# A change to a kernel

A Trainium2 kernel in raw Bass. Each change is traced through the code before it is run; then its result is given, and at the end why.

## The inputs

The reference program's inputs, by name, type and shape:

~~~text
r_x: float32 [1024, 2048]
ids: int32 [1024, 4]
tbl_0: float32 [1000000, 4]
tbl_1: float32 [10000, 4]
tbl_2: float32 [10000, 4]
tbl_3: float32 [100000, 4]
W_top1: float32 [2560, 512]
b_top1: float32 [512]
W_top2: float32 [512, 256]
b_top2: float32 [256]
W_top3: float32 [256, 1]
L0_rec_er_W1: float32 [2048, 2048]
L0_rec_er_b1: float32 [2048]
L0_rec_er_g1: float32 [2048]
L0_rec_er_be1: float32 [2048]
L0_rec_er_W2: float32 [2048, 2048]
L0_rec_er_b2: float32 [2048]
L0_rec_ei_W1: float32 [2048, 2048]
L0_rec_ei_b1: float32 [2048]
L0_rec_ei_g1: float32 [2048]
L0_rec_ei_be1: float32 [2048]
L0_rec_ei_W2: float32 [2048, 2048]
L0_rec_ei_b2: float32 [2048]
L0_rec_Wq_r: float32 [512, 512]
L0_rec_bq_r: float32 [512]
L0_rec_Wq_i: float32 [512, 512]
L0_rec_bq_i: float32 [512]
L0_rec_Wk_r: float32 [512, 512]
L0_rec_bk_r: float32 [512]
L0_rec_Wk_i: float32 [512, 512]
L0_rec_bk_i: float32 [512]
L0_rec_Wv_r: float32 [512, 512]
L0_rec_bv_r: float32 [512]
L0_rec_Wv_i: float32 [512, 512]
L0_rec_bv_i: float32 [512]
L0_rec_Wo_r: float32 [512, 512]
L0_rec_bo_r: float32 [512]
L0_rec_Wo_i: float32 [512, 512]
L0_rec_bo_i: float32 [512]
L0_rec_int_Wr: float32 [4, 512, 512]
L0_rec_int_Wi: float32 [4, 512, 512]
L0_rec_meas_Mr: float32 [512, 512]
L0_rec_meas_Mi: float32 [512, 512]
L0_rec_post_W: float32 [512, 512]
L0_rec_post_b: float32 [512]
L0_rec_post_g: float32 [512]
L0_rec_post_be: float32 [512]
~~~

## The kernel

This version passes the check below. Parts that the changes do not touch are left out, as marked.

~~~python
from contextlib import ExitStack
import concourse.bass as bass
import concourse.mybir as mybir
F32 = mybir.dt.float32
F32R = mybir.dt.float32r
BF16 = mybir.dt.bfloat16
U32 = mybir.dt.uint32
ACT = mybir.ActivationFunctionType
ALU = mybir.AluOpType
AX = mybir.AxisListType
P = 128
TOK = 1024
IN, HID, D, N, OUT = 2048, 2048, 512, 4, 512
# ... lines 14 to 18 left out
W = 512
# ... lines 20 to 24 left out
KD = D // P
CHUNKS_A = 2 * HID // W + 1
MT = N * D // P
RAW = 4
SPL = 4
TR = 8
# ... lines 31 to 36 left out
PC_ATT, PC_INT, PC_TOP = 0, 8 * KD, 8 * KD + 2 * N * KD
N_TOP = 2 * KD + KD + KD + KD // 2
NPIECE = PC_TOP + N_TOP
# ... lines 40 to 45 left out
class Stage:
    def __init__(self, nc, tag):
        self.nc, self.tag, self.ctx, self.sems = nc, tag, ExitStack(), []
    def sb(self, name, shape, dt=F32):
        return self.ctx.enter_context(self.nc.sbuf_tensor(f"{self.tag}_{name}", shape, dt))
    def align(self, to):
        at = -(-(PARTITION - self.nc.sbuf_bytes_remaining) // 32) * 32
        if at % to:
            self.sb(f"pad{at}", [P, (to - at % to) // 4])
    def sem(self, name):
        made = self.ctx.enter_context(self.nc.semaphore(f"{self.tag}_{name}"))
        self.sems.append(made)
        return made
def phase_first_layers(nc, g):
# ... lines 60 to 62 left out
    with s.ctx:
# ... lines 64 to 66 left out
        wraw = s.sb("wraw", [P, RAW, W])
        whi = s.sb("whi", [P, SPL, W], F32R)
        wlo = s.sb("wlo", [P, SPL, W], F32R)
        bias = s.sb("bias", [P, CHUNKS_A * W])
        hst = s.sb("hst", [P, TT, W])
# ... lines 72 to 75 left out
        w_loaded = [s.sem(f"w_loaded{i}") for i in range(RAW)]
# ... lines 77 to 81 left out
        w_split = s.sem("w_split")
# ... lines 83 to 86 left out
        g.spent = [zeroed, made, cols_in, x_hi, x_split, w_hi, w_split, w_used, bank_full, bank_read, stats_done]
# ... lines 88 to 90 left out
        def _(sp):
            def load_w(c, k):
                sp.wait_ge(w_split, c * KI + (k + 1))
                sp.dma_start(wraw[:, k % RAW, :], g.w_first[c, k]).then_inc(w_loaded[k % RAW], 16)
# ... lines 95 to 99 left out
            with sp.Fori(1, CHUNKS_A) as c:
# ... lines 101 to 104 left out
        def _(pool):
# ... lines 106 to 127 left out
            with pool.Fori(0, CHUNKS_A - 1) as c:
# ... lines 129 to 137 left out
        def _(act):
            def w_high(c, k):
                act.wait_ge(w_loaded[k % RAW], c * (16 * KI // RAW) + 16 * (k // RAW + 1))
# ... lines 141 to 148 left out
                act.activation(whi[:, k % SPL, :], wraw[:, k % RAW, :], ACT.Copy).then_inc(w_hi, 1)
            for k in range(KI):
                act.wait_ge(x_loaded[k % XRAW], 16 * (k // XRAW + 1))
                act.activation(xhi[:, k, :], xraw[:, k % XRAW, :], ACT.Copy).then_inc(x_hi, 1)
                w_high(0, k)
            with act.Fori(1, CHUNKS_A - 1) as c:
# ... lines 155 to 162 left out
        def _(dve):
            def w_low(c, k):
                dve.wait_ge(w_hi, c * KI + (k + 1))
                dve.tensor_tensor(wlo[:, k % SPL, :], wraw[:, k % RAW, :], whi[:, k % SPL, :].bitcast(F32),
                                  ALU.subtract).then_inc(w_split, 1)
            def evacuate(c):
                for t in range(TT):
# ... lines 170 to 172 left out
                    dve.tensor_tensor(hst[:, t, :], g.ps[:, t, :], bias[:, bass.ts(c, W)],
                                      ALU.add).then_inc(bank_read, 1)
            def statistics(c):
                for t in range(TT):
                    dve.wait_ge(bank_read, c * TT + (TT + t + 1))
                    dve.bn_stats(g.stats[:, bass.ds(c * TT + t, 1), :], hst[:, t, :]).then_inc(stats_done, 1)
            dve.sem_inc(w_split, RAW)
            for k in range(KI):
                dve.wait_ge(x_hi, k + 1)
                dve.tensor_tensor(xlo[:, k, :], xraw[:, k % XRAW, :], xhi[:, k, :].bitcast(F32),
                                  ALU.subtract).then_inc(x_split, 1)
# ... lines 184 to 190 left out
            with dve.Fori(1, CHUNKS_A - 1) as c:
# ... lines 192 to 197 left out
            for k in range(AHEAD, KI):
# ... lines 199 to 209 left out
                if k in (10, 12):
                    j = (k - 10) // 2
                    dve.wait_ge(g.h_loaded[j], 16)
                    for t in range(TT):
                        m = dve.tensor_scalar(hl[:, j, t, :], hl[:, j, t, :], g.mv[:, t, 0:1], g.rstd[:, t:t + 1],
                                              ALU.subtract, ALU.mult)
# ... lines 216 to 218 left out
        def _(pe):
            pe.sem_inc(bank_read, TT)
            with pe.Fori(0, CHUNKS_A) as c:
                for k in range(KI):
                    pe.wait_ge(x_split, k + 1)
                    pe.wait_ge(w_split, c * KI + (RAW + k + 1))
                    for t in range(TT):
                        if k == 0:
                            pe.wait_ge(bank_read, c * TT + (t + 1))
                        m = split3(pe.matmul, g.ps[:, t, :], xhi[:, k, t * P:(t + 1) * P], xlo[:, k, t * P:(t + 1) * P],
                                   whi[:, k % SPL, :], wlo[:, k % SPL, :], k == 0, k == KI - 1)
# ... lines 230 to 233 left out
def phase_second_layers(nc, g):
    s = Stage(nc, "b")
    CH, ST = 8, 8
    HW = 256
    AHEAD = 3
    with s.ctx:
        ghi, glo = (t[:, :, :].rearrange("p (k a) w -> p k (a w)", a=2) for t in (g.hi, g.lo))
        s.align(512)
        wraw = s.sb("wraw", [P, RAW, W])
        whi = s.sb("whi", [P, SPL, 2, 256], F32R)
        wlo = s.sb("wlo", [P, SPL, 2, 256], F32R)
        hl = g.xraw[:, :, :].rearrange("p (a b) (c f) -> p a (b c) f", a=2, c=4)
        gf = s.sb("gf", [P, 2, TOK])
        shi = s.sb("shi", [P, 2, W // GB, 2, GB], F32R)
# ... lines 248 to 253 stand in the diff
        w_split = s.sem("w_split")
        w_used = s.sem("w_used")
        h_loaded, h_normed = g.h_loaded, g.h_normed
        turned = s.sem("turned")
        gelu_done = s.sem("gelu_done")
        g_hi = s.sem("g_hi")
        g_split = s.sem("g_split")
        acc_full = s.sem("acc_full")
        s_hi = s.sem("s_hi")
# ... lines 263 to 276 stand in the diff
                if i >= TR:
                    sp.wait_ge(g.w_split, i - TR + 1)
                sp.dma_start(g.wraw[:, i, :], g.w_pieces[i]).then_inc(g.w_loaded[i % TR], 16)
        @block.gpsimd
        def _(pool):
            def load_h(br, j):
                pool.wait_ge(turned, br * KI + (2 * j + 2))
                src = g.h_scr[br * 4 + j // 2, :, :, (j % 2) * HW:(j % 2) * HW + HW]
                pool.dma_start(hl[:, j % 2, :, :], src.rearrange("t p f -> p t f")).then_inc(h_loaded[j % 2], 16)
            for old in g.spent:
                pool.sem_clear(old)
            for br in range(2):
                for j in range(2, ST):
                    load_h(br, j)
# ... lines 291 to 293 left out
                with pool.Fori(0, KD) as k:
                    for pair in range(2):
                        for half in range(2):
                            for h, t, done, sent in ((0, shi, s_hi, st_hi), (1, slo, s_split, st_lo)):
                                pool.wait_ge(done, br * (4 * CH) + k * 8 + (4 * pair + 2 * half + 2 + 4 * h))
                                dst = g.s_scr.rearrange(
                                        "e h c p k n b -> p e h c k (n b)")[
                                    :, br:br + 1, h, half * (W // GB):(half + 1) * (W // GB), bass.ds(k, 1),
# ... lines 302 to 305 left out
            for half in range(2):
                pool.wait_ge(st_hi[half], 16 * 2 * CH)
                pool.wait_ge(st_lo[half], 16 * 2 * CH)
        @block.scalar
        def _(act):
            def w_high(c, j):
                act.wait_ge(w_loaded[j % RAW], c * (16 * ST // RAW) + 16 * (j // RAW + 1))
                if j >= SPL:
                    act.wait_ge(w_used, c * (ST - 1) + (j - SPL + 1))
                elif zeroth(c):
                    pass
                elif j < SPL - 1:
                    act.wait_ge(w_used, c * (ST - 1) - (SPL - 2 - j))
                else:
                    act.wait_ge(acc_full, c * 4)
                act.activation(whi[:, j % SPL, :, :].rearrange("p a n -> p (a n)"), wraw[:, j % RAW, :],
                               ACT.Copy).then_inc(w_hi, 1)
            def s_high(br, c):
                for b in range(4):
                    cc = br * CH + c
                    act.wait_ge(acc_full, cc * 4 + (b + 1))
                    act.wait_ge(st_hi[b // 2], cc * 16)
# ... lines 328 to 337 stand in the diff
            def gelu(br, k):
                act.wait_ge(turned, br * KI + (4 + k + 1))
                act.wait_ge(g_split, br * KI + (k + 1))
                act.activation(gf[:, k % 2, :], g.ps[:, 2 * (k % 2):2 * (k % 2) + 2, :].rearrange("p a n -> p (a n)"),
                               ACT.Gelu, bias=gain_shift(br, 1, k),
                               scale=gain_shift(br, 0, k)).then_inc(gelu_done, 1)
            for br in range(2):
                for j in range(ST):
                    w_high(br * CH, j)
                    for k in (2 * j, 2 * j + 1):
                        if j > 0 or br == 0:
                            gelu(br, k)
                        elif k == 0:
                            act.wait_ge(acc_full, CH * 4)
                        act.wait_ge(gelu_done, br * KI + (2 + k + 1))
                        act.activation(ghi[:, k, :], gf[:, k % 2, :], ACT.Copy).then_inc(g_hi, 1)
                for j in range(AHEAD):
                    w_high(br * CH + 1, j)
                s_high(br, 0)
# ... lines 357 to 362 stand in the diff
                for j in range(AHEAD, ST):
                    w_high(br * CH + (CH - 1), j)
                if br == 1:
                    next_high(16)
                else:
                    gelu(1, 0)
                    gelu(1, 1)
                s_high(br, CH - 1)
        @block.vector
        def _(dve):
            def w_low(c, j):
                dve.wait_ge(w_hi, c * ST + (j + 1))
# ... lines 375 to 380 stand in the diff
                    dve.tensor_tensor(g.lo[:, i, :], g.wraw[:, i, :], g.hi[:, i, :].bitcast(F32),
                                      ALU.subtract).then_inc(g.w_split, 1)
            def chunk_bias(cc):
                dve.tensor_copy(b2[:, :], g.cols[:, bass.ds(cc * 2 + COL_B2, 2)]).then_inc(b2_ready, 1)
            def s_low(br, c):
                chunk_bias(br * CH + c)
                dve.wait_ge(b2_ready, br * CH + (c + 1))
                for b in range(4):
                    cc = br * CH + c
                    dve.wait_ge(s_hi, cc * 4 + (b + 1))
                    dve.wait_ge(st_lo[b // 2], cc * 16)
                    dve.scalar_tensor_tensor(out=slo[:, b // 2, :, b % 2, :],
                                             in0=acc[b].rearrange("p (g b) -> p g b", b=GB),
                                             scalar=b2[:, b % 2:b % 2 + 1],
                                             in1=shi[:, b // 2, :, b % 2, :].bitcast(F32), op0=ALU.add,
                                             op1=ALU.subtract).then_inc(s_split, 1)
            def normalise(br, j):
                dve.wait_ge(h_loaded[j % 2], br * (16 * ST // 2) + 16 * (j // 2 + 1))
                for t in range(TT):
                    i = br * TT + t
                    m = dve.tensor_scalar(hl[:, j % 2, t, :], hl[:, j % 2, t, :], mv[:, i, 0:1], rstd[:, i:i + 1],
                                          ALU.subtract, ALU.mult)
                m.then_inc(h_normed, 1)
# ... lines 404 to 409 stand in the diff
                    if 2 <= j + 1 < ST:
                        normalise(br, j + 1)
                    for k in (2 * j, 2 * j + 1):
                        dve.wait_ge(g_hi, br * KI + (k + 1))
                        dve.tensor_tensor(glo[:, k, :], gf[:, k % 2, :], ghi[:, k, :].bitcast(F32),
                                          ALU.subtract).then_inc(g_split, 1)
                for j in range(AHEAD):
                    w_low(br * CH + 1, j)
                if br == 0:
                    for t in range(TT):
                        dve.wait_ge(g.h_stored[t], 16 * CHUNKS_A)
                s_low(br, 0)
# ... lines 422 to 427 stand in the diff
                for j in range(AHEAD, ST):
                    w_low(br * CH + (CH - 1), j)
                    if br == 0 and j < AHEAD + 2:
                        normalise(1, j - AHEAD)
                if br == 1:
                    next_low(16)
                s_low(br, CH - 1)
        @block.tensor
        def _(pe):
            def turn(br, k):
                pe.wait_ge(h_normed, br * ST + (k // 2 + 1))
                pe.wait_ge(gelu_done, br * KI + (k + 1))
                for t in range(TT):
                    m = pe.transpose(g.ps[:, 2 * (k % 2) + t // 4, (t % 4) * P:(t % 4 + 1) * P],
                                     hl[:, (k // 2) % 2, t, (k % 2) * P:(k % 2 + 1) * P], g.ident[:, :])
                m.then_inc(turned, 1)
            def multiply(cc, j, br=None):
                pe.wait_ge(w_split, cc * ST + (RAW + j + 1))
                if br is not None:
                    pe.wait_ge(g_split, br * KI + (2 + 2 * j + 2))
                for b in range(4):
# ... lines 449 to 451 left out
                    for i in range(2):
                        k = 2 * j + i
                        cols = slice(half * W, half * W + W)
                        mm = split3(pe.matmul, acc[b], whi[:, j % SPL, i, m * P:(m + 1) * P],
                                    wlo[:, j % SPL, i, m * P:(m + 1) * P], ghi[:, k, cols], glo[:, k, cols],
                                    k == 0, k == KI - 1)
                    if j == ST - 1:
                        mm.then_inc(acc_full, 1)
                if j < ST - 1:
                    mm.then_inc(w_used, 1)
            pe.sem_inc(turned, 4)
            pe.sem_inc(gelu_done, 2)
            for br in range(2):
# ... lines 465 to 467 left out
                for j in range(ST):
                    if j + 1 < ST:
                        turn(br, 2 * j + 2)
                        turn(br, 2 * j + 3)
                    multiply(br * CH, j, br)
                with pe.Fori(1, CH - 1) as c:
                    for j in range(ST):
                        multiply(br * CH + c, j)
                for j in range(ST):
                    multiply(br * CH + CH - 1, j)
# ... lines 478 to 480 left out
def phase_states(nc, g):
# ... lines 482 to 486 left out
    NP = 8 * KD
# ... lines 488 to 494 left out
    W_MR, W_MI, W_POST, W_T1, W_T2 = 0, KD, 2 * KD, 3 * KD, 4 * KD
    with s.ctx:
        ids, emb, k01 = g.ids_sb, g.emb, g.k01
        whi, wlo = g.hi, g.lo
        wraw = g.wraw
# ... lines 500 to 525 left out
        ef = s.sb("ef", [P, 12, W])
        sqi = s.sb("sqi", [P, 2, W])
        mag = s.sb("mag", [P, N, W])
        inv = s.sb("inv", [P, N, W])
        cs = s.sb("cs", [P, 2, N, W])
        zero = s.sb("zero", [P, N, W], BF16)
        zz = s.sb("zz", [P, W], BF16)
        tt = s.sb("tt", [P, 2, W])
        sqr = s.sb("sqr", [P, 2, W])
        sup = s.sb("sup", [P, 2, W])
        st = s.sb("st", [P, N * N])
        nrm = s.sb("nrm", [P, 3])
        ust = s.sb("ust", [P, 6])
        umv = s.sb("umv", [P, 2])
        usd = s.sb("usd", [P, 2])
        y = s.sb("y", [P, TT])
# ... lines 542 to 548 left out
        ahi, alo = whi[:, 24, :], wlo[:, 24, :]
        zhi, zlo = whi[:, 25, :], wlo[:, 25, :]
        rhi, rlo = whi[:, 26, :], wlo[:, 26, :]
        z = sqi[:, 0, :]
        yt, yj = sqi[:, 1, 0:TOP2], sqi[:, 1, TOP2:]
        def turned(t, x):
            w = 18 + 3 * (t % 2) + x
            return whi[:, w, :], wlo[:, w, :]
# ... lines 557 to 583 left out
        w_loaded, w_hi, w_split = g.w_loaded, g.w_hi, g.w_split
# ... lines 585 to 654 left out
        def blocks(eng, body):
            body(0, True)
            body(1, False)
            with eng.Fori(2, LAST_B) as b:
                body(b, False)
        def last(b):
            return isinstance(b, int) and b == LAST_B
        def pm(b, m):
            return (b_pm, b_q, b_k[:, 0, :], b_k[:, 1, :])[m] if last(b) else b_pm
        B_SUP, B_M, B_POST, B_TOP1, B_TOP2 = 0, 2, 4, 5, 6
        def done_units(t, n):
            return t * N + (N + n + 1)
        def p_of(i, j):
            return tt[:, 0, :]
        @block.sync
        def _(sp):
            def piece(i):
# ... lines 672 to 677 stand in the diff
                    sp.dma_start(sx[:, e, h, :, :, :].bitcast(F32).rearrange("p g k c -> p g (k c)"),
                                 src).then_inc(x_loaded[e], 16)
            def store_a(b):
                for m in range(KD):
                    sp.wait_ge(t_split, b * 8 + (2 * m + 2))
                    for e in range(2):
                        for h, t in enumerate((thi, tlo)):
                            dst = g.a_scr.rearrange("b n p v k t -> b v k p n t")[bass.ds(b, 1), 2 * e + h, m]
                            sp.dma_start(dst.rearrange("o p n t -> p (o n) t"), t[:, m % 2, e, :].bitcast(F32).rearrange(
                                "p (n t) -> p n t", n=N)).then_inc(a_stored[m % 2], 16)
            def reload(b):
                sp.wait_ge(projected, b * 8 + 8)
                for e in range(2):
                    sp.wait_ge(v_full, b * 4 + (2 * e + 2))
                    load_s(b + 1, e)
            for i in range(2):
                sp.sem_inc(a_stored[i], 64)
            load_s(0, 0)
            load_s(0, 1)
            for i in range(24, NP):
                piece(i)
# ... lines 699 to 702 left out
            with sp.Fori(2, LAST_B) as b:
                reload(b)
                store_a(b - 1)
            def load(t, n):
                if not zeroth(t) or n >= 2:
                    sp.wait_ge(multiplied, t * 8 + (2 * n - 2))
                for half in range(P // BT):
                    src = g.a_scr[bass.ds(t * (P // BT) + half, 1), n].rearrange("o p v k t -> p (o v k) t")
                    sp.dma_start(ax[:, n % 2, :, :, half * BT:(half + 1) * BT].bitcast(F32).rearrange(
                        "p v k t -> p (v k) t"), src).then_inc(a_loaded[n % 2], 16)
            def store(t):
                sp.wait_ge(scaled, t + 1)
                sp.dma_start(g.sup_scr[bass.ds(t, 1)].rearrange("o p a n -> p (o a n)"),
# ... lines 716 to 728 left out
            for i in range(NP, NP + 2 * KD):
                piece(i)
# ... lines 731 to 734 left out
            for i in range(NP + 2 * KD, NP + 4 * KD):
                piece(i)
            store_a(LAST_B)
            for i in range(NP + 4 * KD, NP + 6 * KD):
                piece(i)
            load(0, 2)
            sp.wait_ge(wo_full, LAST_B * 4 + 4)
            for i in range(NP + 6 * KD, 2 * NP):
                piece(i)
            load(0, 3)
            for n in range(N):
                load(1, n)
            with sp.Fori(2, LAST) as t:
                for n in range(N):
                    load(t, n)
# ... lines 750 to 771 stand in the diff
            sup_back(5)
            top_x(2)
            store(LAST)
            sup_back(6)
            top_x(3)
            sup_back(7)
            for t in range(4, TT):
                top_x(t)
            done = g.out.rearrange("(t p) o -> p (t o)", p=P)
            sp.wait_ge(y_done, LAST)
            sp.dma_start(done[:, 0:LAST], y[:, 0:LAST], allow_slow_non_contiguous=True).then_inc(out_done, 16)
            sp.wait_ge(y_done, TT)
            sp.dma_start(done[:, LAST:TT], y[:, LAST:TT], allow_slow_non_contiguous=True).then_inc(out_done, 16)
            sp.wait_ge(out_done, 32)
        @block.gpsimd
        def _(pool):
# ... lines 788 to 797 left out
            for t in range(TT):
                pool.wait_ge(projected, (t + 2) * 8 + 5)
                for f, tbl in enumerate((g.tbl_0, g.tbl_1, g.tbl_2, g.tbl_3)):
                    pool.indirect_dma_start(
                        out=emb[:, t, f * N:(f + 1) * N], out_offset=None, in_=tbl,
                        in_offset=bass.IndirectOffsetOnAxis(ap=ids[:, t, f:f + 1].bitcast(U32), axis=0)).then_inc(emb_in, 16)
            fold(0)
            with pool.Fori(1, TT) as t:
                fold(t)
        @block.scalar
        def _(act):
# ... lines 809 to 823 left out
            def pt_evac(b, m):
# ... lines 825 to 827 left out
                act.activation(ptl[:, m % 2, :], pm(b, m), ACT.Copy).then_inc(pt_read, 1)
# ... lines 829 to 838 left out
            def v_evac(b, i):
# ... lines 840 to 842 left out
                act.activation(v[:, i % 2, :, i // 2, :], b_val[i].rearrange("p (h d) -> p h d", h=H),
                               ACT.Copy).then_inc(v_read, 1)
# ... lines 845 to 861 left out
            def pieces(i0, i1):
                for i in range(i0, i1):
                    act.wait_ge(w_loaded[i % TR], 16 * (i // TR + 1))
                    act.activation(whi[:, i % NP, :], wraw[:, i % NP, :], ACT.Copy).then_inc(w_hi, 1)
            def block_body(b, first):
                q_evac(b, 0)
                for m in range(1, KD):
# ... lines 869 to 874 left out
                    if first and m == 1:
                        pieces(M_V * KD, M_O * KD)
                    if first and m == 3:
                        pieces(M_O * KD, NP)
# ... lines 879 to 894 left out
            def negate(t, n):
# ... lines 896 to 898 left out
                for h in range(2):
                    act.activation(ng[:, n % 2, h, :, :], f32(ax[:, n % 2, 2 + h, :, :]), ACT.Copy,
# ... lines 901 to 920 left out
            def strengths(t):
# ... lines 922 to 925 left out
                act.activation(st[:, :], emb[:, bass.ds(t, 1), :].rearrange("p o x -> p (o x)"), ACT.Copy).then_inc(st_in, 1)
# ... lines 927 to 943 left out
            def scale(t):
                act.wait_ge(len_inv, t + 1)
                act.activation(sup[:, :, :], sup[:, :, :], ACT.Copy, scale=nrm[:, 2:3]).then_inc(scaled, 1)
# ... lines 947 to 967 left out
            def sup_high(t):
                for x, sign in ((0, 1), (1, 1), (1, -1)):
# ... lines 970 to 973 left out
                    act.activation(hi, g.ps[:, B_SUP + x, :], ACT.Copy, scale=float(sign)).then_inc(s_hi, 1)
# ... lines 975 to 982 left out
            def amp_high(t):
# ... lines 984 to 986 left out
                act.activation(ahi, g.ps[:, B_POST, :], ACT.Copy).then_inc(a_hi, 1)
# ... lines 988 to 990 left out
            def gelu(t):
# ... lines 992 to 1003 left out
                act.activation(zhi, z, ACT.Copy).then_inc(z_hi, 1)
# ... lines 1005 to 1012 left out
            pieces(NP, NP + 2)
# ... lines 1014 to 1016 left out
            pieces(NP + 2, NP + 4)
# ... lines 1018 to 1023 left out
            pieces(NP + 4, NP + 2 * KD)
# ... lines 1025 to 1027 left out
            pieces(NP + 2 * KD, NP + 3 * KD)
            t_high(LAST_B, 2)
            t_high(LAST_B, 3)
            pieces(NP + 3 * KD, NP + 4 * KD)
            negate(0, 1)
            pieces(NP + 4 * KD, 2 * NP)
            act.wait_ge(k_made, 2)
            negate(0, 2)
            body(0, True)
            with act.Fori(1, LAST) as t:
                body(t, False)
            t = LAST
            squares(t, 0)
            magnitude(t, 0, 1)
# ... lines 1042 to 1050 stand in the diff
            seed(t)
            strengths(t)
            begin(t, 0, 1)
            length(t - 1)
            square_m(0, 0)
            begin(t, 0, 2)
# ... lines 1057 to 1063 stand in the diff
                if e == 4:
                    length(LAST)
                if e < TT:
                    square_m(e, 0)
                if e + 1 < TT:
                    sup_high(e + 1)
                if e - 1 < TT:
                    amp_high(e - 1)
                if 0 <= e - 2 < TT:
# ... lines 1073 to 1080 stand in the diff
                    square_m(e, 1)
                    amplitude(e)
                if e - 1 < TT:
                    deviation(e - 1)
        @block.vector
        def _(dve):
            def k_evac(b, m):
                if not isinstance(b, int) or 4 * b + m >= 2:
                    dve.wait_ge(scored, b * 8 + (2 * m - 2))
                dve.wait_ge(projected, b * 8 + (2 * m + 2))
                for h in range(2):
                    for e, part, at_half, sign in K_PARTS:
                        ins = dve.tensor_scalar(ks[half(at_half), m % 2, h, part, :], b_k[half(h), m % 2, e * C:(e + 1) * C],
                                                bcol(M_K + e, m, half(h)), float(sign), ALU.add, ALU.mult)
# ... lines 1095 to 1110 left out
            def shift(b):
# ... lines 1112 to 1117 left out
                dve.tensor_tensor(dif[:, :, :, :].rearrange("p k g n -> p (k g) n"),
                                  tmag[:, :, :, :].rearrange("p k g n -> p (k g) n"),
                                  top[:, :, :].rearrange("p k g -> p (k g)").unsqueeze(2).to_broadcast([P, KD * GH, N]),
                                  ALU.subtract).then_inc(dif_done, 1)
# ... lines 1122 to 1139 left out
            def o_low(b, m):
                dve.wait_ge(o_hi, b * 8 + (2 * m + 2))
                for e in range(2):
                    for h in range(2):
                        ins = dve.scalar_tensor_tensor(
                            out=olo[half(h), m, e, :], in0=pm(b, m)[half(e), h * C:(h + 1) * C],
                            scalar=bcol(M_V + e, m, half(h)), in1=ohi[half(h), m, e, :].bitcast(F32),
                            op0=ALU.add, op1=ALU.subtract)
                    ins.then_inc(o_split, 1)
            def t_low(b, m):
                dve.wait_ge(a_stored[m % 2], b * 128 + 64 * (m // 2 + 1))
                dve.wait_ge(t_hi, b * 8 + (2 * m + 2))
                for e in range(2):
                    for gr in range(NG):
                        ins = dve.scalar_tensor_tensor(
                            out=by_state(tlo[:, m % 2, e, :])[:, gr], in0=by_group(b_vo[:, m % 2, e * C:(e + 1) * C])[:, gr],
                            scalar=bcol(M_O + e, m), in1=by_state(thi[:, m % 2, e, :].bitcast(F32))[:, gr],
                            op0=ALU.add, op1=ALU.subtract)
                    ins.then_inc(t_split, 1)
            def pieces(i0, i1):
                for i in range(i0, i1):
                    dve.wait_ge(w_hi, i + 1)
                    dve.tensor_tensor(wlo[:, i % NP, :], wraw[:, i % NP, :], f32(whi[:, i % NP, :]),
                                      ALU.subtract).then_inc(w_split, 1)
            def block_body(b, first):
                k_evac(b, 0)
                for m in range(1, KD):
# ... lines 1167 to 1172 left out
                    if first and m == 1:
                        pieces(M_V * KD, M_O * KD)
                    if first and m == 3:
                        pieces(M_O * KD, NP)
# ... lines 1177 to 1300 left out
            def sup_low(t):
                for x, sign in ((0, 1), (1, 1), (1, -1)):
                    hi, lo = turned(t, x if sign > 0 else 2)
                    dve.wait_ge(s_hi, t * 3 + (1 if x == 0 else 3))
                    if sign > 0:
                        ins = dve.tensor_tensor(lo, g.ps[:, B_SUP + x, :], f32(hi), ALU.subtract)
                    else:
                        ins = dve.scalar_tensor_tensor(out=lo, in0=g.ps[:, B_SUP + x, :], scalar=-1.0, in1=f32(hi),
                                                       op0=ALU.mult, op1=ALU.subtract)
# ... lines 1310 to 1315 left out
            def amp_low(t):
                dve.wait_ge(a_hi, t + 1)
                dve.tensor_tensor(alo, g.ps[:, B_POST, :], f32(ahi), ALU.subtract).then_inc(a_split, 1)
            def normalise(t):
# ... lines 1320 to 1330 left out
                dve.tensor_scalar(u, u, umv[:, 0:1], usd[:, 1:2], ALU.subtract, ALU.mult).then_inc(u_ready, 1)
            def z_low(t):
                dve.wait_ge(z_hi, t + 1)
                dve.tensor_tensor(zlo, z, f32(zhi), ALU.subtract).then_inc(z_split, 1)
# ... lines 1335 to 1338 left out
            def r_low(t):
                dve.wait_ge(r_hi, t + 1)
                dve.scalar_tensor_tensor(out=rlo, in0=g.ps[:, B_TOP2, :], scalar=0.0, in1=f32(rhi),
                                         op0=ALU.max, op1=ALU.subtract).then_inc(r_split, 1)
# ... lines 1343 to 1352 left out
            pieces(NP, NP + 2)
# ... lines 1354 to 1356 left out
            pieces(NP + 2, NP + 4)
# ... lines 1358 to 1360 left out
            o_low(LAST_B, 2)
            o_low(LAST_B, 3)
            pieces(NP + 4, NP + 2 * KD)
            t_low(LAST_B, 0)
            t_low(LAST_B, 1)
            pieces(NP + 2 * KD, NP + 3 * KD)
            t_low(LAST_B, 2)
            t_low(LAST_B, 3)
            pieces(NP + 3 * KD, 2 * NP)
            for i in range(2):
                dve.wait_ge(a_stored[i], 64 * (2 * NB + 1))
            body(0, True)
            body(1, False)
            with dve.Fori(2, LAST) as t:
# ... lines 1375 to 1381 stand in the diff
            tile.unit_vector(2)
            tile.unit_vector(3)
            tile.pairs_02()
# ... lines 1385 to 1391 stand in the diff
                if e == 4:
                    inverse_length(LAST)
                if e + 1 < TT:
                    sup_low(e + 1)
                if e - 1 < TT:
                    amp_low(e - 1)
                if 0 <= e - 2 < TT:
                    z_low(e - 2)
# ... lines 1400 to 1406 stand in the diff
                if e < TT:
                    sum_m(e)
                if e - 1 < TT:
                    normalise(e - 1)
                if 0 <= e - 2 < TT:
                    add_rx(e - 2)
                if 0 <= e - 3 < TT:
                    output(e - 3)
                if e == 1:
                    tile.pairs_13()
                if e == 2:
                    tile.product()
        @block.tensor
        def _(pe):
            def project(b, m, i):
                pe.wait_ge(w_split, (M_Q, M_K)[i] * KD + 2 * KD)
# ... lines 1423 to 1431 left out
                for e in range(2):
                    pe.wait_ge(x_loaded[e], b * 32 + 32)
                    for k in range(KD):
                        w = ((M_Q, M_K)[i] + e) * KD + k
                        mm = split3(pe.matmul, out[:, e * C:(e + 1) * C], whi[:, w, m * P:(m + 1) * P],
                                    wlo[:, w, m * P:(m + 1) * P], sx[:, e, 0, :, k, :], sx[:, e, 1, :, k, :],
                                    k == 0, k == KD - 1)
                mm.then_inc(projected, 1)
            def values(b, i):
                pe.wait_ge(w_split, M_O * KD)
# ... lines 1442 to 1451 left out
                for k in range(KD):
                    w = (M_V + e) * KD + k
                    mm = split3(pe.matmul, b_val[i], sx[:, e, 0, gr, k, :], sx[:, e, 1, gr, k, :],
                                whi[:, w, :], wlo[:, w, :], k == 0, k == KD - 1)
# ... lines 1456 to 1488 left out
            def out_part(b, m, e, k0, k1):
                for k in range(k0, k1):
                    w = (M_O + e) * KD + k
                    mm = split3(pe.matmul, b_vo[:, m % 2, e * C:(e + 1) * C], whi[:, w, m * P:(m + 1) * P],
                                wlo[:, w, m * P:(m + 1) * P], ohi[:, k, e, :], olo[:, k, e, :],
                                k == 0, k == KD - 1)
                return mm
            def project_out(b, m):
                if m == 0:
                    pe.wait_ge(w_split, NP)
# ... lines 1499 to 1553 left out
            def vectors(t, n, first):
# ... lines 1555 to 1558 left out
                for part in range(2):
                    for x in range(2):
                        if part == 0 and x == 1:
                            pe.wait_ge(negated, t * 8 + (2 * n + 2))
                        for k in range(KD):
                            w = (2 * n + (x if part == 0 else 1 - x)) * KD + k
                            if part == 0 and first:
                                pe.wait_ge(w_split, NP + w + 1)
                            a = ax[:, n % 2, :, k, :]
                            hi, lo = ((a[:, 0], a[:, 1]), (ng[:, n % 2, 0, k, :], ng[:, n % 2, 1, k, :]) if part == 0
                                      else (a[:, 2], a[:, 3]))[x]
                            mm = split3(pe.matmul, g.ps[:, 2 * n + part, :], hi, lo, whi[:, w, :], wlo[:, w, :],
                                        x == 0 and k == 0, x == 1 and k == KD - 1)
                    mm.then_inc(multiplied, 1)
            def turn_sup(t):
                pe.wait_ge(sup_in[t % 2], 16 * (t // 2 + 1))
                if t == 0:
                    pe.wait_ge(unit, done_units(LAST, 0))
                else:
                    pe.wait_ge(s_split, t * 3)
                for part in range(2):
                    for k in range(KD):
# ... lines 1581 to 1587 stand in the diff
                else:
                    pe.wait_ge(m_squared, 2 * t - 1 + part)
                for i, (x, w) in enumerate(((0, W_MR), (2, W_MI)) if part == 0 else ((0, W_MI), (1, W_MR))):
                    hi, lo = turned(t, x)
                    for k in range(KD):
                        c = slice(k * P, (k + 1) * P)
                        mm = split3(pe.matmul, g.ps[:, B_M + part, :], hi[:, c], lo[:, c], whi[:, w + k, :], wlo[:, w + k, :],
                                    i == 0 and k == 0, i == 1 and k == KD - 1)
                mm.then_inc(measured, 1)
            def turn(src, bank, done):
                for k in range(KD):
                    mm = pe.transpose(g.ps[:, bank, k * P:(k + 1) * P], src[:, k * P:(k + 1) * P], g.ident[:, :])
                mm.then_inc(done, 1)
            def layer(bank, hi, lo, piece, done, width=W):
                for k in range(KD):
                    c = slice(k * P, (k + 1) * P)
                    if width == W:
                        wh, wl = whi[:, piece + k, :], wlo[:, piece + k, :]
                    else:
                        half = slice((k % 2) * width, (k % 2 + 1) * width)
                        wh, wl = whi[:, piece + k // 2, half], wlo[:, piece + k // 2, half]
                    mm = split3(pe.matmul, g.ps[:, bank, 0:width], hi[:, c], lo[:, c], wh, wl, k == 0, k == KD - 1)
                mm.then_inc(done, 1)
            def turn_amp(t):
                pe.wait_ge(amp_done, t + 1)
                if t == 0:
                    pe.wait_ge(unit, done_units(LAST, 2))
                else:
# ... lines 1616 to 1622 stand in the diff
                pe.wait_ge(u_ready, t + 1)
                if t == 0:
                    pe.wait_ge(unit, done_units(LAST, 2))
                else:
# ... lines 1627 to 1633 stand in the diff
                pe.wait_ge(t1_read, t + 1)
                if t == 0:
                    pe.wait_ge(unit, done_units(LAST, 3))
                else:
# ... lines 1638 to 1644 stand in the diff
            for n in range(N):
                vectors(0, n, True)
            with pe.Fori(1, TT) as t:
                for n in range(N):
                    vectors(t, n, False)
            turn_sup(0)
            for e in range(TT + 3):
                if e < TT:
                    measure(e, 0)
                if e + 1 < TT:
                    turn_sup(e + 1)
                if 0 <= e - 1 < TT:
                    turn_amp(e - 1)
                if 0 <= e - 2 < TT:
# ... lines 1659 to 1669 left out
def build(nc, g):
    with ExitStack() as ctx:
# ... lines 1672 to 1675 left out
        g.eps_ln = ctx.enter_context(nc.sbuf_tensor("eps_ln", [P, 1], F32))
        g.tiny = ctx.enter_context(nc.sbuf_tensor("tiny", [P, 1], F32))
        g.none = ctx.enter_context(nc.sbuf_tensor("none", [P, 1], F32))
        g.tiny_hd = ctx.enter_context(nc.sbuf_tensor("tiny_hd", [P, 1], F32))
        s = Stage(nc, "g")
        ctx.enter_context(s.ctx)
        g.ids_sb = s.sb("ids", [P, TT, N], mybir.dt.int32)
        g.emb = s.sb("emb", [P, TT, N * N])
        g.k01 = s.sb("k01", [P, 2])
        s.align(512)
        g.hi = s.sb("hi", [P, 2 * KI, W], F32R)
        with nc.sbuf_tensor("g_wraw", [P, 2 * KI, W], F32) as g.wraw:
            pass
        g.lo = s.sb("lo", [P, 2 * KI, W], F32R)
# ... lines 1690 to 1695 stand in the diff
            g.mv_done, g.std_done, g.rstd_done, g.h_normed = (
                s.sem(n) for n in ("mv_done", "std_done", "rstd_done", "h_normed"))
            g.h_loaded = [s.sem(f"h_loaded{i}") for i in range(2)]
            at = Stage(nc, "x")
            ctx2.enter_context(at.ctx)
            at.align(512)
            g.xraw = at.sb("raw", [P, 4, TOK])
            phase_first_layers(nc, g)
            phase_second_layers(nc, g)
        phase_states(nc, g)
class Tensors:
    pass
def layout(inputs):
    import numpy as np
# ... lines 1710 to 1719 left out
    out["w_second"] = np.concatenate(second)
# ... lines 1721 to 1727 left out
    pieces = []
    for n in ("Wq_r", "Wq_i", "Wk_r", "Wk_i", "Wv_r", "Wv_i", "Wo_r", "Wo_i"):
        pieces.append(e(n).T.reshape(KD, P, W))
    for n in range(N):
        for t in ("int_Wr", "int_Wi"):
            pieces.append(e(t)[n].T.reshape(KD, P, W))
    for n in ("meas_Mr", "meas_Mi", "post_W"):
        pieces.append(e(n).T.reshape(KD, P, W))
    pieces.append(a["W_top1"][:OUT].reshape(KD, P, W))
    pieces.append(a["W_top2"].reshape(2, 2, P, TOP2).transpose(0, 2, 1, 3).reshape(2, P, W))
    out["w_pieces"] = np.concatenate(pieces)
# ... lines 1739 to 1743 left out
def program(nc, arrays):
    def tensor(name):
        v = arrays[name]
        return nc.dram_tensor(name, v.shape, mybir.dt.from_np(v.dtype), kind="ExternalInput").ap()
    g = Tensors()
    g.x_t, g.w_first, g.row1 = tensor("x_t"), tensor("w_first"), tensor("row1")
    g.w_second, g.cols_in = tensor("w_second"), tensor("cols_in")
    g.w_pieces, g.row2, g.ids = tensor("w_pieces"), tensor("row2"), tensor("ids")
    g.tbl_0, g.tbl_1, g.tbl_2, g.tbl_3 = tensor("tbl_0"), tensor("tbl_1"), tensor("tbl_2"), tensor("tbl_3")
    g.out = nc.dram_tensor("out", (TOK, 1), F32, kind="ExternalOutput").ap()
    g.h_scr = nc.dram_tensor("h_scr", (CHUNKS_A, TT, P, W), F32, kind="Internal").ap()
    g.s_scr = nc.dram_tensor("s_scr", (2, 2, TOK // GB, P, KD, N, GB), F32, kind="Internal").ap()
    g.a_scr = nc.dram_tensor("a_scr", (TOK // BT, N, P, 4, KD, BT), F32, kind="Internal").ap()
    g.sup_scr = nc.dram_tensor("sup_scr", (TT, P, 2, D), F32, kind="Internal").ap()
# ... lines 1758 to 1767 left out
~~~

## The check

Each version is built for the chip and then run in the instruction-level simulator with its race detector on. The run must end, and the outputs must be finite and agree with the reference within bounds. A version can fail by a data race, a semaphore race, a deadlock, NaN or inf, wrong values, a read of memory that it has not written, or a refusal by the build. The simulator fills memory that was never written with NaN and refuses most reads of bytes that still belong to an earlier tile.

## Change 1, to the kernel above

~~~diff
--- before.py
+++ after.py
@@ -248,6 +248,12 @@
         slo = s.sb("slo", [P, 2, W // GB, 2, GB], F32R)
         mv, rstd = g.mv, g.rstd
         b2 = s.sb("b2", [P, 2])
+        praw = s.sb("praw", [P, W])
+        pnew = s.sb("pnew", [P, 2, W])
+        p_loaded = s.sem("p_loaded")
+        p_hi = s.sem("p_hi")
+        p_split = s.sem("p_split")
+        p_stored = s.sem("p_stored")
         b2_ready = s.sem("b2_ready")
         w_loaded = [s.sem(f"w_loaded{i}") for i in range(RAW)]
         w_hi = s.sem("w_hi")
@@ -263,14 +269,38 @@
         s_split = s.sem("s_split")
         st_hi = [s.sem(f"stored_hi{i}") for i in range(2)]
         st_lo = [s.sem(f"stored_lo{i}") for i in range(2)]
+        def first_top(br, c):
+            return (c - 1) * 2 if br == 0 else c + (2 * (CH - 2) - 1)
         block = s.ctx.enter_context(nc.Block())
         acc = [g.ps[:, 4 + i, :] for i in range(4)]
         @block.sync
         def _(sp):
-            with sp.Fori(0, 2 * CH) as c:
+            def ring(c, j):
+                sp.wait_ge(w_split, c * ST + (j + 1))
+                sp.dma_start(wraw[:, j % RAW, :], g.w_second[c, j]).then_inc(w_loaded[j % RAW], 16)
+            def top_load(p):
+                sp.wait_ge(p_split, p + 1)
+                sp.dma_start(praw[:, :], g.w_pieces[bass.ds(p + PC_TOP, 1)].rearrange("o p w -> p (o w)")).then_inc(p_loaded, 16)
+            def top_store(p):
+                sp.wait_ge(p_split, p + 2)
+                sp.dma_start(g.w_scr[bass.ds(p, 1)].rearrange("o p h w -> p (o h) w"), pnew[:, :, :]).then_inc(p_stored, 16)
+            for br in range(2):
                 for j in range(ST):
-                    sp.wait_ge(w_split, c * ST + (j + 1))
-                    sp.dma_start(wraw[:, j % RAW, :], g.w_second[c, j]).then_inc(w_loaded[j % RAW], 16)
+                    ring(br * CH, j)
+                with sp.Fori(1, CH - 1) as c:
+                    for j in range(ST):
+                        ring(br * CH + c, j)
+                        if j == 0:
+                            top_load(first_top(br, c))
+                        if j == 5:
+                            top_store(first_top(br, c))
+                        if br == 0 and j == 5:
+                            top_load(first_top(br, c) + 1)
+                        if br == 0 and j == ST - 1:
+                            top_store(first_top(br, c) + 1)
+                for j in range(ST):
+                    ring(br * CH + CH - 1, j)
+            sp.wait_ge(p_stored, 16 * (N_TOP + 1))
             for i in range(24):
                 if i % 4 == 0:
                     sp.wait_ge(w_used, (2 * CH - 1) * (ST - 1) + (i // 4 + 1))
@@ -328,10 +358,15 @@
                     act.wait_ge(b2_ready, cc + 1)
                     act.activation(shi[:, b // 2, :, b % 2, :], acc[b].rearrange("p (g b) -> p g b", b=GB), ACT.Identity,
                                    bias=b2[:, b % 2:b % 2 + 1]).then_inc(s_hi, 1)
+            def top_high(p):
+                act.wait_ge(p_loaded, p * 16 + 16)
+                act.wait_ge(p_stored, p * 16 + 16)
+                act.activation(pnew[:, 0, :].bitcast(F32R), praw[:, :], ACT.Copy).then_inc(p_hi, 1)
             def next_high(n):
                 for i in range(n):
                     act.wait_ge(g.w_loaded[i % TR], 16 * (i // TR + 1))
                     act.activation(g.hi[:, i, :], g.wraw[:, i, :], ACT.Copy).then_inc(g.w_hi, 1)
+            act.sem_inc(p_stored, 16)
             def gain_shift(br, x, k):
                 i = (2 * br + x) * KI + k
                 return g.cols[:, i:i + 1]
@@ -357,6 +392,10 @@
                 with act.Fori(1, CH - 1) as c:
                     for j in range(AHEAD, ST):
                         w_high(br * CH + c, j)
+                        if j == 4:
+                            top_high(first_top(br, c))
+                        if br == 0 and j == ST - 1:
+                            top_high(first_top(br, c) + 1)
                     for j in range(AHEAD):
                         w_high(br * CH + c + 1, j)
                     s_high(br, c)
@@ -375,6 +414,9 @@
                 dve.tensor_tensor(wlo[:, j % SPL, :, :].rearrange("p a n -> p (a n)"), wraw[:, j % RAW, :],
                                   whi[:, j % SPL, :, :].bitcast(F32).rearrange("p a n -> p (a n)"),
                                   ALU.subtract).then_inc(w_split, 1)
+            def top_low(p):
+                dve.wait_ge(p_hi, p + 1)
+                dve.tensor_tensor(pnew[:, 1, :].bitcast(F32R), praw[:, :], pnew[:, 0, :], ALU.subtract).then_inc(p_split, 1)
             def next_low(n):
                 for i in range(n):
                     dve.wait_ge(g.w_hi, i + 1)
@@ -404,6 +446,7 @@
             dve.sem_inc(w_split, RAW)
             dve.sem_inc(g_split, 2)
             dve.sem_inc(s_split, 4)
+            dve.sem_inc(p_split, 1)
             for br in range(2):
                 for j in range(ST):
                     w_low(br * CH, j)
@@ -422,6 +465,10 @@
                 with dve.Fori(1, CH - 1) as c:
                     for j in range(AHEAD, ST):
                         w_low(br * CH + c, j)
+                        if j == 4:
+                            top_low(first_top(br, c))
+                        if br == 0 and j == ST - 1:
+                            top_low(first_top(br, c) + 1)
                     for j in range(AHEAD):
                         w_low(br * CH + c + 1, j)
                     s_low(br, c)
@@ -672,6 +719,10 @@
                 if i >= TR:
                     sp.wait_ge(w_split, i - TR + 1)
                 sp.dma_start(wraw[:, i % NP, :], g.w_pieces[i]).then_inc(w_loaded[i % TR], 16)
+            def top_weights(q, i0, n):
+                for h, to in enumerate((whi, wlo)):
+                    sp.dma_start(to[:, i0:i0 + n, :].bitcast(F32),
+                                 g.w_scr[i0:i0 + n, :, h, :].rearrange("i p w -> p i w")).then_inc(w_loaded[q], 16)
             def load_s(b, e):
                 for h in range(2):
                     src = g.s_scr[e, h].rearrange("c p k n b -> p c (k n b)")[:, bass.ds(b * NG, NG), :]
@@ -750,22 +801,21 @@
                 store(t - 2)
             for n in range(3):
                 load(LAST, n)
-            for i in range(2 * NP, 2 * NP + 2 * KD):
-                piece(i)
+            top_weights(0, W_MR, KD)
+            top_weights(0, W_MI, KD)
             load(LAST, 3)
             store(LAST - 2)
             sp.wait_ge(multiplied, LAST * 8 + 6)
             sup_back(0)
-            for i in range(2 * NP + 2 * KD, 2 * NP + 4 * KD):
-                piece(i)
+            top_weights(1, W_POST, KD)
+            top_weights(2, W_T1, KD)
             top_x(0)
             top_x(1)
             sp.dma_start(row, g.row2.rearrange("o n -> (o n)").partition_broadcast(P)).then_inc(row_in, 16)
             sp.wait_ge(multiplied, LAST * 8 + 8)
             sup_back(1)
             sup_back(2)
-            for i in range(2 * NP + 4 * KD, 2 * NP + N_TOP):
-                piece(i)
+            top_weights(3, W_T2, N_TOP - W_T2)
             store(LAST - 1)
             sup_back(3)
             sup_back(4)
@@ -1042,9 +1092,7 @@
             negate(t, 3)
             squares(t, 1)
             magnitude(t, 1, 2)
-            pieces(2 * NP, 2 * NP + KD)
             squares(t, 2)
-            pieces(2 * NP + KD, 2 * NP + 2 * KD)
             squares(t, 3)
             sup_high(0)
             magnitude(t, 2, 4)
@@ -1057,7 +1105,6 @@
             scale(t - 1)
             sup_high(1)
             begin(t, 0, 3)
-            pieces(2 * NP + 2 * KD, 2 * NP + 3 * KD)
             square_m(0, 1)
             amplitude(0)
             for e in range(1, TT + 3):
@@ -1073,8 +1120,6 @@
                     gelu(e - 2)
                 if 0 <= e - 3 < TT:
                     relu(e - 3)
-                if e == 1:
-                    pieces(2 * NP + 3 * KD, 2 * NP + N_TOP)
                 if e == 4:
                     scale(LAST)
                 if e < TT:
@@ -1375,7 +1420,6 @@
                 body(t, False)
             tile = Tile(LAST, False)
             tile.units()
-            pieces(2 * NP, 2 * NP + 2 * KD)
             sup_low(0)
             tile.pair(0, 1)
             tile.refine()
@@ -1385,7 +1429,6 @@
             inverse_length(LAST - 1)
             sup_low(1)
             tile.pairs_03()
-            pieces(2 * NP + 2 * KD, 2 * NP + 3 * KD)
             sum_m(0)
             dve.wait_ge(row_in, 16)
             for e in range(1, TT + 3):
@@ -1400,7 +1443,6 @@
                 if 0 <= e - 3 < TT:
                     r_low(e - 3)
                 if e == 1:
-                    pieces(2 * NP + 3 * KD, 2 * NP + N_TOP)
                     tile.pairs_12()
                 if e == 2:
                     tile.pairs_23()
@@ -1581,7 +1623,7 @@
                         mm = pe.transpose(g.ps[:, B_SUP + part, k * P:(k + 1) * P], e_sup[t % 2][:, part, k, :], g.ident[:, :])
                     mm.then_inc(s_turned, 1)
             def measure(t, part):
-                pe.wait_ge(w_split, 2 * NP + W_POST)
+                pe.wait_ge(w_loaded[0], 2 * NP // TR * 16 + 64)
                 pe.wait_ge(s_split, t * 3 + 3)
                 if t == 0:
                     pe.wait_ge(unit, done_units(LAST, 1))
@@ -1616,7 +1658,7 @@
                     pe.wait_ge(u_read, t)
                 turn(amp, B_POST, a_turned)
             def post(t):
-                pe.wait_ge(w_split, 2 * NP + W_T1)
+                pe.wait_ge(w_loaded[1], 2 * NP // TR * 16 + 32)
                 pe.wait_ge(a_split, t + 1)
                 layer(B_POST, ahi, alo, W_POST, posted)
             def turn_z(t):
@@ -1627,7 +1669,7 @@
                     pe.wait_ge(t1_read, t)
                 turn(u, B_TOP1, z_turned)
             def top_one(t):
-                pe.wait_ge(w_split, 2 * NP + W_T2)
+                pe.wait_ge(w_loaded[2], 2 * NP // TR * 16 + 32)
                 pe.wait_ge(z_split, t + 1)
                 layer(B_TOP1, zhi, zlo, W_T1, top1)
             def turn_r(t):
@@ -1638,7 +1680,7 @@
                     pe.wait_ge(y_step, t)
                 turn(tx[t % 2], B_TOP2, r_turned)
             def top_two(t):
-                pe.wait_ge(w_split, 2 * NP + N_TOP)
+                pe.wait_ge(w_loaded[3], 2 * NP // TR * 16 + 32)
                 pe.wait_ge(r_split, t + 1)
                 layer(B_TOP2, rhi, rlo, W_T2, top2, TOP2)
             pe.sem_inc(unit, N)
@@ -1690,6 +1732,7 @@
         g.w_loaded = [s.sem(f"w_loaded{i}") for i in range(TR)]
         g.w_hi = s.sem("w_hi")
         g.w_split = s.sem("w_split")
+        g.w_scr = nc.dram_tensor("w_scr", (N_TOP, P, 2, W), F32, kind="Internal").ap()
         with nc.sbuf_tensor("stats", [P, CHUNKS_A * TT, 6], F32) as g.stats, ExitStack() as ctx2:
             g.mv = ctx2.enter_context(nc.sbuf_tensor("mv", [P, 2 * TT, 2], F32))
             g.rstd = ctx2.enter_context(nc.sbuf_tensor("rstd", [P, 2 * TT], F32))
~~~

### Trace

1. Hunks, in order.
- Second layers: adds SBUF tiles `praw` [P, 512] (2 KiB per partition) and `pnew` [P, 2, 512] (4 KiB), and semaphores `p_loaded`, `p_hi`, `p_split`, `p_stored`.
- sp there: unrolls the `wraw` ring by branch, adds `top_load` and `top_store`, ends with a `p_stored` wait.
- act: `top_high`, `p_stored` seeded by 16. dve: `top_low`, `p_split` seeded by 1. Both are called at j == 4, and at j == 7 for br 0.
- States, sp: pieces 64..81 become `top_weights` DMAs from `g.w_scr` into `whi`/`wlo` slots 0..17.
- States, act and dve: the `pieces(2 * NP ...)` calls go.
- States, pe: four waits move from `w_split` to `w_loaded[0..3]`.
- Build: DRAM tensor `w_scr` (18, P, 2, 512).

2. Piece numbers. KD = 4, so PC_TOP = 32 + 32 = 64 and N_TOP = 8 + 4 + 4 + 2 = 18. For br 0, c = 1..6 gives p = 0, 2, .., 10 and each +1, so 0..11. For br 1, `c + (2 * (CH - 2) - 1)` = c + 11 gives 12..17. All 18 rows are written once, and `bass.ds(p + PC_TOP, 1)` ends at 81, the last row of `w_pieces`.

3. Piece counters.
- `top_load(0)` waits for `p_split` 1, the seed. `top_load(1)` waits for 2, so `top_low(0)` has finished with `praw`.
- `top_high(0)` waits for `p_loaded` 16 and `p_stored` 16 (seed). `top_high(1)` waits for `p_stored` 32, so store 0 has finished reading `pnew`.
- `top_store(0)` waits for `p_split` 2, that is low 0.
- Last: `top_store(17)` waits for 19 = 1 + 18, and the final wait 16 * 19 = 304 = 16 + 18 * 16.
At most one load and one store are in flight, so no early engine counts can mix with another DMA's.

4. Can the sp order lock up? In trip c of br 0, sp issues ring 0, load, ring 1..5, store, load, ring 6, 7, store. The store at j == 5 needs dve past `w_low(c, 4)`, whose ring load has already been issued. The store after ring 7 needs `top_high` after `w_high(c, 7)`, also already issued. Neither needs ring(c + 1, 0). The `w_used` waits of act need pe on pieces 0..3 of chunk c, already split. No cycle appears in the printed waits.

5. Operands. ACT Copy writes F32R through a bitcast of an F32 tile, then dve reads the rounded value as F32 and subtracts from `praw`. All are SBUF operands of 4-byte types over all partitions. The DMA shapes are [P, 512], [P, 2, 512] and [P, n, 512] on both sides, with no cast.

6. Slots overwritten in states. Could `top_weights` write weights that pe still reads? `vectors(t, n)` uses slots 8n..8n+7. `load(LAST, 2)` waits for `multiplied` LAST * 8 + 2, so n = 0 is done and slots 0..7 are free for MR and MI. The waits at +6 and +8 then free slots 8..15 and 16..17. `turned` begins at slot 18 and `ahi` at 24, outside the new writes.

7. The new pe waits. Pieces 0..63 put 8 increments of 16 on each `w_loaded`, so 128. Queue 0 then gets four DMAs, 192 = 128 + 64; queues 1..3 get two each, 160. Each wait asks for the whole total. sp has passed `multiplied` values that follow every w_split of pieces 32..63, so the older waits of act on these semaphores are met before.

8. Removed waits. `measure`, `turn_amp`, `turn_z` and `turn_r` still wait for `unit` at t == 0, which frees their banks, and `sup_low` waits for `s_hi`. On sp, `w_split` 65..74 are no longer waited for before `top_x(0)`, the row load and `sup_back(3)`. The definitions of `tx`, `row` and `e_sup` are left out, so nothing is concluded there.

9. Space. Global `hi` and `lo` take 64 KiB each and `xraw` 16 KiB. First layers add 8 + 8 + 8 + 18 + 16 = 58 KiB. Second layers had 8 * 6 = 48 KiB and now have 54, below the first layers' peak. The build has room.

10. Whose bytes do the new tiles occupy? Stage a is released before stage b opens, so both start after `xraw`. Printed stage a: `wraw` 0..8, `whi` 8..16, `wlo` 16..24, `bias` 24..42 (9 * 2 KiB), `hst` 42..58 KiB. Stage b: `wraw`, `whi`, `wlo` 0..24, `gf` 24..32, `shi` 32..40, `slo` 40..48, `b2` at 48, then `praw` about 48..50 and `pnew` 50..54 KiB. So `praw` falls on `hst` rows t = 3 and 4, `pnew` on t = 4..6. Unseen stage-a tiles ahead of `hst` would need 8 KiB or more to clear `praw`, which would put that stage near 214 KiB against the 208 KiB usable figure of the Trainium skill's SBUF page.

11. Who still reads `hst`? It goes to `h_scr`, and its completion is `g.h_stored[t]`. The printed guard in this phase is on dve: `dve.wait_ge(g.h_stored[t], 16 * CHUNKS_A)`, placed after `w_low(0, 0..7)` and `w_low(1, 0..2)`, just before `s_low(0, 0)`. That protects `slo`, whose tail overlaps `hst` at 42..48 KiB.

12. Does that guard reach `praw`? Its first writer is the DMA of `top_load(0)` at br 0, c = 1, j = 0. sp's waits before it are ring(1, 0) with `w_split` >= 9, which with the seed 4 means `w_low(0, 4)`, and `p_split` >= 1, seeded by dve before the loop. Both dve events lie before the `h_stored` wait. Reaching `w_low(0, 4)` shows that normalising and one `multiply` ran, which need statistics and early chunks of `h_scr`, not completion of chunk 8's store. The Trainium skill's DMA page says that the ordering between DMAs comes from the completion semaphore, not from the queue. No printed line gives sp that order.

13. `pnew` is different. `top_high(0)` follows `w_high(1, 4)`, which waits for `w_used` 8, so `multiply(1, 0)`. Its reuse of `acc` must follow `s_low(0, 0)` and thus the guard (the accumulator wait itself is in left-out lines). Only the `praw` load runs ahead.

14. Weighing. Counts, pieces, slots and shapes close. The open place is the load into `praw`, over bytes that the last `hst` stores may still read, with the `h_stored` wait on another engine and later than the event sp waits for. The reservation is the hidden end of the first phase, which could order sp after those stores. The forecast is a data race on `praw` against `hst`, early in the second layers.

Verdict before the run: it fails with a data race (chance of passing: 32 in 100).

### Result

The version passed the check. It also gave the right result on a Trainium2 chip.

## Why change 1 passed

A near version deadlocked:

~~~text
DeadlockException: Deadlock detected!
simulate(): machine quiescent with 41 timeline(s) still parked — deadlock:
  core 0 I-11632: parked on SemWait { wait: SyncWait { sync_type: semaphore, id: 146, ant_name: Some("b_p_split"), wait_mode: sem_ge_reg, wait_value: None, wait_reg: Some("SP_tmp_1611") }, receive_overhead_ns: 0 }
  core 0 I-11655: parked on SemWait { wait: SyncWait { sync_type: semaphore, id: 161, ant_name: Some("b_s_hi"), wait_mode: sem_ge_reg, wait_value: None, wait_reg: Some("Pool_tmp_1903") }, receive_overhead_ns: 8 }
[cut]
~~~

From that version to this one:

~~~diff
--- before.py
+++ after.py
@@ -293,7 +293,7 @@
                         if j == 0:
                             top_load(first_top(br, c))
-                        if j == 3:
+                        if j == 5:
                             top_store(first_top(br, c))
-                        if br == 0 and j == 4:
+                        if br == 0 and j == 5:
                             top_load(first_top(br, c) + 1)
                         if br == 0 and j == ST - 1:
~~~

The place most likely to break is the order on sp inside one trip of `sp.Fori(1, CH - 1)`. `top_store(p)` waits for `p_split` to reach p + 2, which needs `top_low(p)`. That in turn needs `top_high(p)`. On act, `top_high` stands after `w_high(c, 4)`, and on dve `top_low` stands after `w_low(c, 4)`. Piece 4 of the chunk must therefore be loaded by `ring(c, 4)` before the store's wait can be met.

`if j == 5: top_store(...)` places the store behind `ring(c, 4)`. In the near version `if j == 3` placed it in front. sp then waited for work that needed a load still behind it on sp itself, a cycle at the first trip, c = 1, p = 0.

The message agrees. sp is parked on `b_p_split` with a register value; the top store is the likely wait, since the seed already meets `top_load(0)`. Pool on `b_s_hi` is likely downstream, because act stops before `s_high(br, c)`.

The second load's move from 4 to 5 does not itself break the cycle: even at 4 it follows `ring(c, 4)`. The second store follows `ring(c, 7)`, which `top_high` at `j == ST - 1` needs. The rule comes from the code: an engine's queue runs its waits in order.

The trace in hindsight. Step 4 tested the decisive order and closed it correctly. Step 12, carried into step 14, went wrong. It used "the ordering between DMAs comes from the completion semaphore, not from the queue" for a write after a read. That page's warning concerns a DMA reading what an earlier one writes. The same section says that when a later descriptor completes on one queue of one engine, an earlier one has finished reading.

The load into `praw` needs only that the `hst` stores have finished reading. Before it, sp waits through `w_split` for `w_low(0, 4)`, hence for completed `ring(0, ...)` loads. That chain proves those loads; the issuer of the `hst` stores is not printed, so the closing order is not shown. Step 14 made an unproved order the leading fault. The pass shows no race in the simulator; the correct chip result does not prove the order.

Step 6 is loose: the wait at +6 already frees slots up to 23.

To carry over. When a store is slipped into an engine's load ring, list every ring load that its wait depends on through the other engines, and check that each is issued before the store. For bytes reused after a DMA read, ask what proves that the read has finished, separately from what proves a write has landed.
